# A change to a kernel

A Trainium2 kernel in raw Bass. Each change is traced through the code before it is run; then its result is given, and at the end why.

## The inputs

The reference program's inputs, by name, type and shape:

~~~text
x: float32 [3125, 128]
src: int32 [53125]
dst: int32 [53125]
edge_attr_32: float32 [53125, 32]
L0_gnn_Wq: float32 [128, 128]
L0_gnn_bq: float32 [128]
L0_gnn_Wk: float32 [128, 128]
L0_gnn_bk: float32 [128]
L0_gnn_Wv: float32 [128, 128]
L0_gnn_bv: float32 [128]
L0_gnn_We: float32 [32, 8]
L0_gnn_be: float32 [8]
L0_gnn_Wo: float32 [128, 128]
L0_gnn_bo: float32 [128]
L1_gnn_W: float32 [128, 128]
L1_gnn_b: float32 [128]
~~~

## The kernel

This version passes the check below. Parts that the changes do not touch are left out, as marked.

~~~python
from contextlib import ExitStack
import numpy as np
import concourse.bass as bass
# ... lines 4 to 9 stand in the diff
AX_X = mybir.AxisListType.X
P = 128
N = 3125
NT = 25
NPAD = NT * P
E = 53125
T = 13
GE = P * T
GROUPS = -(-E // GE)
H = 8
DH = 16
D = 128
EF = 32
C = H * (DH + 1)
# ... lines 24 to 28 left out
HI, LO = 50, 64
# ... lines 30 to 35 left out
        self.nc, self.eng, self.sem, self.base, self.k = nc, eng, sem, base, 0
    def mark(self, ins):
        self.k += 1
        ins.then_inc(self.sem, 1)
    def sync(self):
        self.eng.wait_ge(self.sem, self.base + self.k)
    def then(self, ins):
        self.mark(ins)
        self.eng.wait_ge(self.sem, self.base + self.k)
    def check(self, total):
        assert self.k == total, (self.k, total)
def wait_apart(eng, sem, value, passed):
    if not isinstance(value, int):
        value = eng.to_reg(value)
    eng.wait_ge(*passed)
    eng.wait_ge(sem, value)
# ... lines 52 to 57 stand in the diff
NN = 2
NE1 = 1
NN1 = 13
def rsqrt(link, y, v, t):
    nc_v = link.nc.vector
    link.then(nc_v.tensor_scalar(y.bitcast(I32), v.bitcast(I32), 1, None, ALU.logical_shift_right))
    link.then(nc_v.tensor_scalar(y.bitcast(I32), y.bitcast(I32), -1.0, float(0x5F3759DF), ALU.mult, ALU.add))
    for _ in range(3):
# ... lines 66 to 72 stand in the diff
    x2_tab = nc.dram_tensor("x2_tab", (NPAD, D + 1), F32, kind="Internal").ap()
    hs_tab = nc.dram_tensor("hs_tab", (NPAD, D), F32, kind="Internal").ap()
    dinv_tab = nc.dram_tensor("dinv_tab", (NPAD, 1), F32, kind="Internal").ap()
    od_tab = nc.dram_tensor("od_tab", (NPAD, 1), F32, kind="Internal").ap()
# ... lines 77 to 79 left out
    with ExitStack() as ctx:
        def sb(name, shape, dt=F32):
            return ctx.enter_context(nc.sbuf_tensor(name, shape, dt))
        def pb(name, shape, dt=F32):
            return ctx.enter_context(nc.psum_tensor(name, shape, dt))
        def sem(name):
            return ctx.enter_context(nc.semaphore(name))
        ident = sb("ident", [P, P])
        iota = sb("iota", [P, P])
        imj = sb("imj", [P, P])
# ... lines 90 to 96 left out
        be_s = sb("be_s", [1, H])
        wo_s = sb("wo_s", [P, D])
# ... lines 99 to 105 left out
        first_i = sb("first_i", [P, GROUPS], I32)
        first_f = sb("first_f", [P, GROUPS])
        base_f = sb("base_f", [P, GROUPS])
        base_i = sb("base_i", [P, GROUPS], I32)
        delta = sb("delta", [P, GROUPS])
        ofirst = sb("ofirst", [P, GROUPS])
        dloc = sb("dloc", [P, GROUPS, T])
        fwd_reset = sb("fwd_reset", [P, GROUPS, T])
        bwd_reset = sb("bwd_reset", [P, GROUPS, T])
        fwd_reset8 = sb("fwd_reset8", [P, GROUPS, H, T])
        bwd_reset8 = sb("bwd_reset8", [P, GROUPS, H, T])
# ... lines 117 to 128 left out
        xt = sb("xt", [P, NT, D + 1])
# ... lines 130 to 137 left out
        idx = sb("idx", [P, 2, T], I32)
# ... lines 139 to 141 left out
        kv = sb("kv", [P, 2, T, 2 * D])
        S = sb("S", [P, 2, T, P])
        ST = sb("ST", [P, 2, T, P])
        prod = sb("prod", [P, 2, 4, D])
# ... lines 146 to 159 left out
        shift = sb("shift", [P, 2, P])
        R = sb("R", [P, 2, C + 1])
        fb = sb("fb", [P, H])
        rden = sb("rden", [P, H])
# ... lines 164 to 172 left out
        ss_t = sb("ss_t", [P, NT])
        dinv_t = sb("dinv_t", [P, NT])
        sm = sb("sm", [P, 8, NT])
        rat = sb("rat", [P, NT])
# ... lines 177 to 188 stand in the diff
        e_query = kv[:, 0, 0, 0:D]
        e_kv = kv[:, 0, 1, :]
        e_old = kv[:, 0, 2, 0:SC]
        e_new = kv[:, 0, 3, 0:SC]
        e_prod = kv[:, 0, 4, 0:D]
        same_dst, same_src, far_dst, dst_rep, src_rep = [ST[:, 0, i, :] for i in range(5)]
        sc_rep = S[:, 0, 0:H, :]
        sc_seen = S[:, 1, 0:H, :]
        e_wv = wv[:, 0, :]
# ... lines 198 to 205 stand in the diff
        ps_s = [pb(f"ps_s{i}", [P, 512]) for i in range(2)]
        ps_b = pb("ps_b", [P, 512])
        ps_r = pb("ps_r", [P, 512])
        ps_c = pb("ps_c", [P, 512])
        ps_f = pb("ps_f", [P, 512])
        p_bias = ps_c[:, 384:384 + HT]
        p_v1 = ps_b[0:H, 128:256]
        p_c1 = ps_b[:, 256:256 + H]
        p_v2 = ps_b[0:H, 288:416]
        p_c2 = ps_b[:, 416:416 + H]
        p_rc = ps_c[:, 0:C + 1]
        p_fb = ps_c[:, 256:256 + H]
        s_in = sem("s_in")
# ... lines 219 to 238 left out
        s_tab = [sem(f"s_tab{i}") for i in range(2)]
# ... lines 240 to 287 left out
        s_b1d = sem("s_b1d")
        s_hs = sem("s_hs")
# ... lines 290 to 295 left out
        s_odl = sem("s_odl")
        s_dvst = sem("s_dvst")
        s_odw = sem("s_odw")
        s_faults = sem("s_faults")
# ... lines 300 to 305 stand in the diff
        s_agg1 = sem("s_agg1")
        s_R1 = sem("s_R1")
        s_ss1 = sem("s_ss1")
        s_zz1 = sem("s_zz1")
# ... lines 310 to 321 left out
        (s_e_blank1, s_e_init1, s_e_idx1, s_e_put1, s_e_rep1, s_e_repT1, s_e_same1, s_e_sum1, s_e_new1, s_e_own1) = (
            s_dfac, s_fac, s_facd, s_z, s_p, s_wv, s_agg, s_agg1, s_rc, s_R)
        s_e_got1 = s_g1
        (s_n_got1, s_n_z1, s_n_ss1, s_n_norm1, s_n_th1, s_n_y1, s_n_put1, s_n_own1) = (
            s_xw1[0], s_zz1, s_ss1, s_norm1, s_th1, s_y1, s_yst, s_d1)
# ... lines 327 to 332 stand in the diff
            return bank[:, i % 4 * D:(i % 4 + 1) * D]
        def known(g):
            return isinstance(g, int)
        def orderly(eng, passed):
            wait_apart(eng, s_orderly, 1, passed)
            return eng.to_reg(eng.value_load(orderly_i[0:1, 0:1], min_val=0, max_val=1))
        @block.sync
        def _(sp):
            for c in range(NT // PCH):
                rows = slice(PCH * c, PCH * c + PCH)
                sp.dma_start(xt[:, rows, 0:D], node_rows(x)[:, rows, :]).then_inc(s_xin[c], 16)
            for dst, src in ((wqkv_s[:], wqkv), (bqkv_s[:], bqkv.partition_broadcast(P)), (ident[:], ident_in)):
                sp.dma_start(dst, src).then_inc(s_w, 16)
            for dst, src in ((iota[:], iota_in), (imj[:], imj_in),
# ... lines 347 to 353 stand in the diff
            for k in range(4):
                sp.dma_start(we4[EF * k:EF * k + EF, H * k:H * k + H], we).then_inc(s_in, 16)
            for c in range(NT // PCH):
                sp.wait_ge(s_qkv, PCH * (c + 1))
                rows = slice(PCH * c, PCH * c + PCH)
                sp.dma_start(node_rows(q_tab)[:, rows, :], qkv[:, c % 2, :, 0:D]).then_inc(s_tab[c % 2], 16)
                sp.dma_start(node_rows(kv_tab)[:, rows, :], qkv[:, c % 2, :, D:3 * D]).then_inc(s_tab[c % 2], 16)
# ... lines 361 to 363 left out
            sp.dma_start(line[:], line_tab.partition_broadcast(H)).then_inc(s_line, 16)
            sp.wait_ge(s_base, 1)
            sp.wait_ge(s_tab[0], 32 * 3)
            sp.wait_ge(s_tab[1], 32 * 2)
            def base_of(g):
                return sp.value_load(base_i[0:1, g:g + 1] if known(g) else base_i[0:1, bass.ds(g, 1)],
                                     min_val=0, max_val=N - P)
            def load_edges(g, b):
                if not (known(g) and g < 2):
                    wait_apart(sp, s_bias, g - 1, (s_base, 1))
                sp.dma_start(attr_s[:, b, 0:3, :],
                             attr[bass.ds(g, 1), 0:3 * P, :].rearrange("o (k p) e -> p (o k) e", p=P)).then_inc(s_attr[b], 16)
                sp.dma_start(attr_s[0:EF, b, 3, :],
                             attr[bass.ds(g, 1), 3 * P:T * EF, :].rearrange("o p e -> p (o e)")).then_inc(s_attr[b], 16)
# ... lines 378 to 380 left out
                sp.dma_start(qwin[:, b, :], q_tab[bass.ds(w, P), :]).then_inc(s_qwin[b], 16)
            def load_nodes(g, b):
# ... lines 383 to 385 left out
                sp.dma_start(xwin[:, b, 0:D], x[bass.ds(w, P), :]).then_inc(s_xwin[b], 16)
            def store_nodes(g, b):
# ... lines 388 to 391 left out
                sp.dma_start(x2_tab[bass.ds(w, P), :], x2[:, b, :]).then_inc(s_x2st, 16)
            in_order = orderly(sp, (s_base, 1))
            with sp.If_eq(in_order, 1):
# ... lines 395 to 399 left out
                sp.dma_start(x2_tab[N:NPAD, :], zero_rows[:]).then_inc(s_pad, 16)
# ... lines 401 to 463 left out
            with sp.Else():
# ... lines 465 to 468 left out
                def node_tile(n, rows=P):
                    sp.dma_start(e_old[:, 0:D], sum_tab[bass.ds(n * P, P), :]).then_inc(s_n_got1, 16)
                    sp.dma_start(xwin[:, 0, 0:D], x2_tab[bass.ds(n * P, P), 0:D]).then_inc(s_n_got1, 16)
                    sp.dma_start(xwin[:, 0, D:D + 1], dinv_tab[bass.ds(n * P, P), :]).then_inc(s_n_got1, 16)
                    wait_apart(sp, s_n_y1, n + 1, (s_base, 1))
                    sp.dma_start(out[bass.ds(n * P, rows), :], y_out[0:rows, 0, :]).then_inc(s_n_put1, 16)
# ... lines 475 to 479 left out
        def _(pool):
            nc.gpsimd.memset(we4[:], 0.0).then_inc(s_pool0, 1)
            pool.wait_ge(s_tab[0], 32 * 3)
            pool.wait_ge(s_tab[1], 32 * 2)
            def at(j):
                return bass.IndirectOffsetOnAxis(ap=e_idx[:, j:j + 1], axis=0)
            def gather(g, b):
                wait_apart(pool, s_idx, g + 1, (s_tab[0], 32 * 3))
                if not (known(g) and g < 2):
                    wait_apart(pool, s_wv, g - 1, (s_tab[0], 32 * 3))
                for c, (t0, t1) in enumerate(CH):
                    for t in range(t0, t1):
                        pool.indirect_dma_start(out=kv[:, b, t, :], out_offset=None, in_=kv_tab,
                                                in_offset=bass.IndirectOffsetOnAxis(ap=idx[:, b, t:t + 1], axis=0))\
# ... lines 494 to 501 left out
            with pool.Else():
                pool.wait_ge(s_e_init, 16 * (NT + 1))
                with pool.Fori(0, TILES) as k:
                    wait_apart(pool, s_e_idx, 2 * k + 2, (s_tab[0], 32 * 3))
                    for i, (rows, tab, j) in enumerate(((e_query, q_tab, 0), (e_kv, kv_tab, 1), (e_old, state_tab, 0),
                                                        (e_od[:, 0:1], od_tab, 1))):
                        pool.indirect_dma_start(out=rows, out_offset=None, in_=tab, in_offset=at(j)).then_inc(s_e_got[i], 16)
                    wait_apart(pool, s_e_new, k + 1, (s_tab[0], 32 * 3))
                    pool.indirect_dma_start(out=state_tab, out_offset=at(0), in_=e_new, in_offset=None).then_inc(s_e_put[0], 16)
# ... lines 511 to 530 stand in the diff
                    wait_apart(pool, s_e_idx1, 2 * k + 2, (s_tab[0], 32 * 3))
                    pool.indirect_dma_start(out=e_kv[:, 0:D], out_offset=None, in_=hs_tab, in_offset=at(1)).then_inc(s_e_got1[0], 16)
                    pool.indirect_dma_start(out=e_old[:, 0:D], out_offset=None, in_=sum_tab, in_offset=at(0))\
                        .then_inc(s_e_got1[1], 16)
                    wait_apart(pool, s_e_new1, k + 1, (s_tab[0], 32 * 3))
                    pool.indirect_dma_start(out=sum_tab, out_offset=at(0), in_=e_new[:, 0:D], in_offset=None)\
                        .then_inc(s_e_put1, 16)
        @block.vector
        def _(dve):
# ... lines 540 to 547 left out
            def set_idx(g, b, ready):
                V.tensor_copy(idx[:, b, :], src_i[:, g, :] if known(g) else
                              src_i[:, bass.ds(g, 1), :].rearrange("p g t -> p (g t)")).then_inc(ready, 1)
# ... lines 551 to 568 left out
            def norm_tile(i):
                if i >= 4:
                    dve.wait_ge(s_xnT, i - 3)
                V.tensor_scalar(xn[:, i % 4, :], xt[:, i, 0:D], mv[:, i, 0:1], rs_a[:, i:i + 1],
                                ALU.subtract, ALU.mult).then_inc(s_xn, 1)
            def qkv_tile(i):
                c = i // PCH
                dve.wait_ge(s_qkvp, i + 1)
                if i % PCH == 0 and c >= 2:
                    dve.wait_ge(s_tab[c % 2], 32 * (c // 2))
                V.tensor_tensor(qkv[:, c % 2, i % PCH, :], ps_q[i % 2][:, 0:3 * D], bqkv_s[:],
# ... lines 580 to 586 stand in the diff
                norm_tile(i + 3)
                qkv_tile(i)
            GT3 = [P, GROUPS, T]
            pre.then(V.tensor_copy(first_f[:], first_i[:]))
            pre.then(V.tensor_scalar(base_f[:], first_f[:], float(N - P), None, ALU.min))
            V.tensor_copy(base_i[:], base_f[:]).then_inc(s_base, 1)
            pre.mark(V.memset(delta[:, 0:1], 0.0))
            pre.mark(V.tensor_tensor(delta[:, 1:], base_f[:, 1:], base_f[:, :-1], ALU.subtract))
# ... lines 595 to 600 stand in the diff
            pre.mark(V.tensor_tensor(checks[:, c1_:c2_], dst_i[:, :, 0], before_i[:], ALU.is_lt))
            pre.mark(V.scalar_tensor_tensor(out=checks[:, c2_:c3].rearrange("p (g t) -> p g t", g=GROUPS), in0=dloc[:],
# ... lines 603 to 609 stand in the diff
                    norm_tile(i + 3)
                qkv_tile(i)
                if i == 8:
                    dve.wait_ge(s_faultsT, 1)
                    pre.then(V.tensor_reduce(faults_row[:, 0:1], ps_b[0:1, 0:P], AX_X, ALU.add))
                    V.tensor_scalar(orderly_i[:], faults_row[:, 0:1], 0.5, None, ALU.is_lt).then_inc(s_orderly, 1)
            pre.mark(V.tensor_tensor(ofirst[:], first_f[:], base_f[:], ALU.subtract))
# ... lines 617 to 624 left out
            V.tensor_scalar(nloc[:], dloc[:], -1.0, None, ALU.mult).then_inc(s_nloc, 1)
# ... lines 626 to 630 left out
            def col(tile, g):
                return tile[:, g:g + 1] if known(g) else tile[:, bass.ds(g, 1)]
            def col3(tile, g):
                return (tile[:, g:g + 1, :] if known(g) else tile[:, bass.ds(g, 1), :]).rearrange("p g t -> p (g t)")
            def one_hots(g, b, used, ready, t0=0):
                if not (known(g) and g < 2):
                    dve.wait_ge(used, g - 1)
                V.tensor_scalar(shift[:, b, :], imj[:], col(delta, g), None, ALU.is_equal).then_inc(ready, 1)
                V.tensor_tensor(S[:, b, t0:T, :], col3(dloc, g)[:, t0:T].unsqueeze(2).to_broadcast([P, T - t0, P]),
                                iota[:].unsqueeze(1).to_broadcast([P, T - t0, P]), ALU.is_equal).then_inc(ready, 1)
            one_hots(0, 0, None, s_S, TA)
            dve.wait_ge(s_partT, 1)
            V.tensor_copy(part_rows[0:GROUPS, :], ps_b[0:GROUPS, 0:P]).then_inc(s_partrow, 1)
            V.tensor_copy(part_rows[GROUPS:, :], ps_b[GROUPS:2 * GROUPS, 0:P][:, ::-1]).then_inc(s_partrow, 1)
# ... lines 645 to 652 left out
            def source_one_hots(g, b):
                if not (known(g) and g < 2):
                    dve.wait_ge(s_hist, g - 1)
                for oh, part, m in ((oh_hi, hi_f, HI), (oh_lo, lo_f, LO)):
                    V.tensor_tensor(oh[:, b], col3(part, g).unsqueeze(1).to_broadcast([P, m, T]),
                                    rep_hi[:, 0:m, :], ALU.is_equal).then_inc(s_oh, 1)
            def add_counts(g):
# ... lines 660 to 662 left out
                V.tensor_tensor(od_s[:], od_s[:], ps_f[0:HI, 3 * D:3 * D + LO], ALU.add).then_inc(s_od, 1)
# ... lines 664 to 759 left out
            def step(g, b, edges=True, nodes=True, more=True, far=True):
                A = Steps(nc, dve, s_dA, NA * g)
# ... lines 762 to 830 left out
            def node_tile(n):
# ... lines 832 to 836 left out
                V.tensor_tensor(agn[:].rearrange("p (h d) -> p h d", h=H), old3[:, :, 0:DH],
                                rden[:].unsqueeze(2).to_broadcast([P, H, DH]), ALU.mult).then_inc(s_n_agn, 1)
                dve.wait_ge(s_n_o, n + 1)
                V.tensor_tensor(x2[:, 0, 0:D], ps_f[:, D:2 * D], e_kv[:, 0:D], ALU.add).then_inc(s_n_x2, 1)
                V.tensor_copy(x2[:, 0, D:D + 1], e_old[:, H + C:SC]).then_inc(s_n_x2, 1)
                st.check(NN)
            def edge_tile1(k):
# ... lines 844 to 846 left out
                V.tensor_scalar(same_dst, ps_s[0][:, 0:P], e_ids[:, 0:1], None, ALU.is_equal).then_inc(s_e_same1, 1)
# ... lines 848 to 850 left out
                V.tensor_tensor(e_new[:, 0:D], e_old[:, 0:D], ps_r[:, 0:D], ALU.add).then_inc(s_e_new1, 1)
                dve.wait_ge(s_e_put1, 16 * k + 16)
            def node_tile1(n):
# ... lines 854 to 863 left out
                V.scalar_tensor_tensor(out=y_out[:, 0, :], in0=agn[:], scalar=a_, in1=xwin[:, 0, 0:D],
                                       op0=ALU.mult, op1=ALU.add).then_inc(s_n_y1, 1)
                st.check(NN1)
            in_order = orderly(dve, (s_tab[0], 32))
            with dve.If_eq(in_order, 1):
# ... lines 869 to 874 left out
                step(GROUPS - 1, 1, more=False, far=False)
                step(GROUPS, 0, edges=False)
            with dve.Else():
# ... lines 878 to 881 left out
                V.memset(od_t[:], 0.0).then_inc(s_e_blank, 1)
                dve.wait_ge(s_e_init, 16 * (NT + 1))
                with dve.Fori(0, TILES) as k:
# ... lines 885 to 895 stand in the diff
            M_.then(V.tensor_tensor(v2[:, 1, :], xt[:, :, D], od_t[:], ALU.add))
            M_.then(V.tensor_scalar(v2[:, 1, :], v2[:, 1, :], 1.0, None, ALU.max))
            rsqrt(M_, y2[:], v2[:], t2[:])
            V.tensor_copy(dinv_t[:], y2[:, 1, :]).then_inc(s_dinv, 1)
            for i in range(NT):
                if i >= 4:
                    dve.wait_ge(s_xn2T, i - 3)
                V.tensor_scalar(xn[:, i % 4, :], xt[:, i, 0:D], mv[:, i, 0:1], y2[:, 0, i:i + 1],
                                ALU.subtract, ALU.mult).then_inc(s_xn2, 1)
# ... lines 905 to 923 left out
            M_.then(V.scalar_tensor_tensor(out=t_, in0=lnv[:], scalar=-0.5, in1=ser, op0=ALU.mult, op1=ALU.add))
            M_.then(V.scalar_tensor_tensor(out=t_, in0=nc_, scalar=SERIES_BELOW, in1=t_, op0=ALU.is_lt, op1=ALU.mult))
            M_.then(V.scalar_tensor_tensor(out=at_, in0=lnv[:], scalar=0.5, in1=t_, op0=ALU.mult, op1=ALU.add))
            M_.then(V.tensor_tensor(a_, at_, y_, ALU.mult))
            M_.then(V.tensor_tensor(a_, a_, y2[:, 1, :], ALU.mult))
            dve.wait_ge(s_h1, NT)
            for i in range(NT):
                dve.wait_ge(s_b1d, i + 1)
                V.scalar_tensor_tensor(out=hs_t[:, i, :], in0=h1_of(i), scalar=a_[:, i:i + 1], in1=b1d[:, i % 2, :],
# ... lines 933 to 949 stand in the diff
                V.tensor_tensor(nrm[:], ss[:], y_, ALU.mult).then_inc(s_norm1, 1)
                dve.wait_ge(s_th1, g + 1)
                st.then(V.tensor_scalar(a_, y_, 1e15, th[:], ALU.min, ALU.mult))
                if not (known(g) and g < 2):
                    dve.wait_ge(s_yst, 16 * (g - 1))
# ... lines 955 to 970 stand in the diff
                    edge_tile1(k)
                with dve.Fori(0, NT) as n:
                    node_tile1(n)
        @block.scalar
        def _(act):
            A = nc.scalar
            for i in range(NT):
                act.wait_ge(s_xnT, i + 1)
# ... lines 979 to 985 stand in the diff
                if 0 in chunks and not (known(g) and g < 2):
                    act.wait_ge(s_agg, g - 1)
                for c in chunks:
                    t0, t1 = CH[c]
                    for t in range(t0, t1):
                        A.activation(S[:, b, t, :], iota[:], ACT.Abs, bias=nloc[:, g, t:t + 1] if known(g) else
                                     nloc[:, bass.ds(g, 1), t:t + 1].rearrange("p g t -> p (g t)")).then_inc(s_Sab, 1)
                    act.wait_ge(s_Sab, TA * g + t1)
                    A.activation(S[:, b, t0:t1, :], S[:, b, t0:t1, :], ACT.Relu, bias=1.0, scale=-1.0).then_inc(s_Sa, 1)
            def turn_copies(g, b, chunks):
                if 0 in chunks and not (known(g) and g < 2):
                    act.wait_ge(s_qt, NCH * (g - 1))
                for c in chunks:
# ... lines 999 to 1001 left out
                    A.copy(ST[:, b, t0:t1, :].rearrange("p t e -> p (t e)"), ps_s[c % 2][:, 0:w]).then_inc(s_st, 1)
            def agg_copy(g):
# ... lines 1004 to 1006 left out
                A.copy(agT[:], ps_f[:, 0:D]).then_inc(s_agT, 1)
            def edge_part(g, b):
                act.wait_ge(s_dfac, g + 1)
                A.activation(fac[:], dfac[:], ACT.Exp).then_inc(s_fac, 1)
# ... lines 1011 to 1030 left out
            for h in range(H):
                A.copy(fwd_reset8[:, :, h, :], fwd_reset[:]).then_inc(s_reset8, 1)
                A.copy(bwd_reset8[:, :, h, :], bwd_reset[:, :, ::-1]).then_inc(s_reset8, 1)
# ... lines 1034 to 1042 left out
            with act.Else():
                with act.Fori(0, TILES) as k:
                    wait_apart(act, s_e_z, 2 * k + 2, (s_reset, 2))
                    A.activation(e_exp[:], e_exp[:], ACT.Exp).then_inc(s_e_exp, 1)
                with act.Fori(0, NT) as n:
                    wait_apart(act, s_n_agTp, n + 1, (s_reset, 2))
                    A.copy(agT[:], ps_f[:, 0:D]).then_inc(s_n_agT, 1)
            for i in range(NT):
# ... lines 1051 to 1053 left out
                A.activation(hT[:, i % 2, :], turned[i % 2][:, 0:D], ACT.Relu).then_inc(s_h2T, 1)
            act.wait_ge(s_dinv, 1)
            for i in range(2):
                A.activation(b1d[:, i, :], b1_s[:], ACT.Copy, scale=dinv_t[:, i:i + 1]).then_inc(s_b1d, 1)
            act.wait_ge(s_nc, 1)
            A.activation(lnv[:], rat[:], ACT.Ln, bias=1.0).then_inc(s_ln, 1)
            for i in range(2, NT):
                act.wait_ge(s_hs, i - 1)
                A.activation(b1d[:, i % 2, :], b1_s[:], ACT.Copy, scale=dinv_t[:, i:i + 1]).then_inc(s_b1d, 1)
            def norm_part(g):
                act.wait_ge(s_zz1, g + 1)
# ... lines 1065 to 1076 stand in the diff
                    A.activation(hsq[:, 0, :], agn[:], ACT.Square, accum_out=ss[:]).then_inc(s_n_ss1, 1)
                    wait_apart(act, s_n_norm1, n + 1, (s_reset, 2))
                    A.activation(th[:], nrm[:], ACT.Tanh).then_inc(s_n_th1, 1)
        @block.tensor
        def _(pe):
            M = nc.tensor
            pe.wait_ge(s_w, 16 * 3)
            def turn_tile(i):
# ... lines 1085 to 1087 left out
                M.transpose(ps_s[i % 2][:, 0:D], xn[:, i % 4, :], ident[:]).then_inc(s_xnT, 1)
            turn_tile(0)
            for i in range(NT):
                if i + 1 < NT:
                    turn_tile(i + 1)
                pe.wait_ge(s_hT, i + 1)
                if i >= 2:
# ... lines 1095 to 1101 stand in the diff
            M.transpose(ps_b[0:2 * GROUPS, 0:P], part_reset[:].rearrange("p k g -> p (k g)"), ident[:]).then_inc(s_partT, 1)
            def turn(g, b, chunks):
                for c in chunks:
# ... lines 1105 to 1109 left out
                    if not (known(g) and g == 0 and c < 2):
                        pe.wait_ge(s_st, NCH * g + c - 1)
                    for t in range(t0, t1):
                        mm = M.transpose(ps_s[c % 2][:, (t - t0) * P:(t - t0 + 1) * P], S[:, b, t, :], ident[:])
                    mm.then_inc(s_stp, 1)
            def bias(g, b, parts):
                if 0 in parts:
# ... lines 1117 to 1119 left out
                    pe.wait_ge(s_attr[b], 32 * ((g - b) // 2 + 1) if known(g) else (g + (2 - b)) * 16)
                for k in parts:
                    r, w = (P, 4 * H) if k < 3 else (EF, H)
                    mm = M.matmul(p_bias[:, 4 * H * k:4 * H * k + w], attr_s[0:r, b, k, :], we4[0:r, 0:w],
                                  start=False, stop=k == 3)
                if 3 in parts:
                    mm.then_inc(s_bias, 1)
            def query(g, b, chunks):
                if 0 in chunks:
                    pe.wait_ge(s_qwin[b], 16 * ((g - b) // 2 + 1) if known(g) else (g + (2 - b)) * 8)
                for c in chunks:
# ... lines 1131 to 1134 left out
                    for t in range(t0, t1):
                        mm = M.matmul(ps_q[c % 2][:, (t - t0) * D:(t - t0 + 1) * D], ST[:, b, t, :], qwin[:, b, :],
                                      start=True, stop=True)
                    mm.then_inc(s_qt, 1)
            def window_sums(g, b, bias_read=True):
                pe.wait_ge(s_wv, g + 1)
                for t in range(T):
                    mm = M.matmul(ps_r[:, 0:C + 1], S[:, b, t, :], wv[:, t, :], start=(t == 0), stop=(t == T - 1))
                mm.then_inc(s_agg, 1)
# ... lines 1144 to 1149 left out
                M.matmul(p_fb, isf[:], facd[:], start=True, stop=True).then_inc(s_rc, 1)
            def step(g, b, edges=True, nodes=True, more=True):
# ... lines 1152 to 1155 left out
                if edges:
# ... lines 1157 to 1159 left out
                    for t in range(T):
                        mm = M.matmul(ps_f[0:HI, 3 * D:3 * D + LO], oh_hi[:, b, :, t], oh_lo[:, b, :, t],
# ... lines 1162 to 1180 left out
                if nodes:
# ... lines 1182 to 1185 left out
                    M.matmul(ps_f[:, D:2 * D], agT[:], wo_s[:], start=False, stop=True).then_inc(s_o, 1)
# ... lines 1187 to 1204 left out
            with pe.Else():
                past = (s_part, 1)
                with pe.Fori(0, TILES) as k:
                    wait_apart(pe, s_e_rep, 2 * k + 2, past)
                    M.transpose(ps_s[0][:, 0:P], dst_rep, ident[:])
                    M.transpose(ps_s[0][:, P:2 * P], src_rep, ident[:]).then_inc(s_e_repT, 1)
                    wait_apart(pe, s_e_attr, 16 * k + 16, past)
                    M.matmul(ps_b[:, 0:H], ones_row[:], be_s[:], start=True, stop=False)
                    M.matmul(ps_b[:, 0:H], e_attr, we4[0:EF, 0:H], start=False, stop=True).then_inc(s_e_bias, 1)
                    wait_apart(pe, s_e_sc, k + 1, past)
                    for h in range(H):
                        mm = M.transpose(ps_q[h // 4][:, h % 4 * P:(h % 4 + 1) * P], sc_rep[:, h, :], ident[:])
                    mm.then_inc(s_e_scT, 1)
                    wait_apart(pe, s_e_wv, 2 * k + 2, past)
                    M.matmul(ps_r[:, 0:C + 1], same_dst, e_wv, start=True, stop=True)
                    M.matmul(ps_r[:, C + 1:C + 2], same_src, e_wv[:, C:C + 1], start=True, stop=True).then_inc(s_e_sum, 1)
                with pe.Fori(0, NT) as n:
                    wait_apart(pe, s_n_agn, n + 1, past)
                    M.transpose(ps_f[:, 0:D], agn[:], ident[:]).then_inc(s_n_agTp, 1)
                    wait_apart(pe, s_n_agT, n + 1, past)
                    M.matmul(ps_f[:, D:2 * D], ones_row[:], bo_s[:], start=True, stop=False)
                    M.matmul(ps_f[:, D:2 * D], agT[:], wo_s[:], start=False, stop=True).then_inc(s_n_o, 1)
            def turn_node(i):
# ... lines 1228 to 1230 left out
                M.transpose(turned[i % 2][:, 0:D], xn[:, i % 4, :], ident[:]).then_inc(s_xn2T, 1)
            turn_node(0)
            for i in range(NT):
                if i + 1 < NT:
# ... lines 1235 to 1254 stand in the diff
                    M.transpose(ps_s[0][:, 0:P], dst_rep, ident[:]).then_inc(s_e_repT1, 1)
                    wait_apart(pe, s_e_same1, k + 1, past)
                    wait_apart(pe, s_e_got1[0], 16 * k + 16, past)
                    M.matmul(ps_r[:, 0:D], same_dst, e_kv[:, 0:D], start=True, stop=True).then_inc(s_e_sum1, 1)
def kernel(**inputs):
    import concourse.bacc as _bacc
    from concourse.bass_utils import run_bass_kernel_spmd as _run
    a = {k: np.ascontiguousarray(v) for k, v in inputs.items()}
    def filled(v, rows, value=0):
        full = np.full((rows,) + v.shape[1:], value, v.dtype)
        full[:len(v)] = v
# ... lines 1266 to 1271 stand in the diff
    before = np.concatenate([np.full(1, -1, np.int32), runs[:-1, T - 1]]).reshape(GROUPS, P).T
    after = np.concatenate([runs[1:, 0], np.full(1, -1, np.int32)]).reshape(GROUPS, P).T
    attr = filled(a["edge_attr_32"], GROUPS * GE).reshape(GROUPS, P, T * EF).transpose(0, 2, 1)
    rows, cols = np.indices((P, P)).astype(np.float32)
    ins = {
        "x": filled(a["x"], NPAD),
        "src_t": lanes(src).reshape(P, GROUPS * T),
# ... lines 1279 to 1284 stand in the diff
        "we": a["L0_gnn_We"], "be": a["L0_gnn_be"][None, :],
        "wo": a["L0_gnn_Wo"], "bo": a["L0_gnn_bo"][None, :],
        "w1t": a["L1_gnn_W"].T, "b1": a["L1_gnn_b"][None, :],
        "ident_in": np.eye(P, dtype=np.float32), "iota_in": cols, "imj_in": rows - cols,
# ... lines 1289 to 1293 left out
    out = nc.dram_tensor("out", (N, D), F32, kind="ExternalOutput").ap()
    build(nc, out=out, **aps)
    r = _run(nc, [{f"in_{k}": v for k, v in ins.items()}], core_ids=[0])
    return r.results[0]["out"]
~~~

## The check

Each version is built for the chip and then run in the instruction-level simulator with its race detector on. The run must end, and the outputs must be finite and agree with the reference within bounds. A version can fail by a data race, a semaphore race, a deadlock, NaN or inf, wrong values, a read of memory that it has not written, or a refusal by the build. The simulator fills memory that was never written with NaN and refuses most reads of bytes that still belong to an earlier tile.

## Change 1, to the kernel above

~~~diff
--- before.py
+++ after.py
@@ -4,6 +4,7 @@
 from concourse import mybir
 F32 = mybir.dt.float32
 BF16 = mybir.dt.bfloat16
+F16 = mybir.dt.float16
 I32 = mybir.dt.int32
 ALU = mybir.AluOpType
 ACT = mybir.ActivationFunctionType
@@ -52,6 +53,10 @@
 NA = 11
 NB = 5
 N1 = 13
+DG = GROUPS // 2
+W = 16
+BANKS = [(0, 4), (4, 8), (8, 12), (12, 16), (16, 20), (20, 24), (24, NT)]
+ROUND = 12582912.0
 SC = H + C + 1
 TILES = GROUPS * T
 NE = 14
@@ -66,7 +71,7 @@
         link.then(nc_v.tensor_tensor(t, y, y, ALU.mult))
         link.then(nc_v.scalar_tensor_tensor(out=t, in0=t, scalar=-0.5, in1=v, op0=ALU.mult, op1=ALU.mult))
         link.then(nc_v.scalar_tensor_tensor(out=y, in0=t, scalar=1.5, in1=y, op0=ALU.add, op1=ALU.mult))
-def build(nc, x, src_t, dst_t, dst_before, dst_after, dst_first, attr, wqkv, bqkv, we, be, wo, bo, w1t, b1,
+def build(nc, x, src_t, dst_t, dst_before, dst_after, dst_first, dst_run, src_run, run_first, attr, wqkv, bqkv, we, be, wo, bo, w1t, b1,
           ident_in, iota_in, imj_in, out):
     q_tab = nc.dram_tensor("q_tab", (NPAD, D), F32, kind="Internal").ap()
     kv_tab = nc.dram_tensor("kv_tab", (NPAD, 2 * D), F32, kind="Internal").ap()
@@ -177,12 +182,31 @@
         lnv = sb("lnv", [P, NT])
         b1d = sb("b1d", [P, 2, D])
         hs_t = qkv[:].rearrange("p a c d -> p (a c d)")[:, 0:NT * D].rearrange("p (n d) -> p n d", d=D)
-        y_out = sb("y_out", [P, 2, D])
+        y_out = b1d
         ss = sb("ss", [P, 1])
         sm1 = sb("sm1", [P, 4])
         th = sb("th", [P, 1])
         nrm = sb("nrm", [P, 1])
-        checks = prod[:].rearrange("p a t d -> p (a t d)")[:, 0:2 * GROUPS * T + GROUPS + 2]
+        src_run_i = sb("src_run_i", [P, DG, T], I32)
+        run_row = sb("run_row", [P, DG, T])
+        run_base_i = sb("run_base_i", [P, DG, T], I32)
+        def place(tile, at, n=DG * T):
+            return tile[:, at * DG * T:at * DG * T + n]
+        def runs(words):
+            return words.rearrange("p (g t) -> p g t", g=DG)
+        early = S[:, 1].rearrange("p t e -> p (t e)")
+        run_first_i = runs(place(early, 0)).bitcast(I32)
+        dst_run_i = runs(place(early, 1)).bitcast(I32)
+        run_base = runs(place(early, 2))
+        late = bwd_reset8[:].rearrange("p g h t -> p (g h t)")
+        src_hi = runs(place(late, 0))
+        src_key = runs(place(late, 1))
+        iota_key = place(late, 2, NT * W // 2).bitcast(F16)
+        zeros_b = place(late, 3, 256)[0:1, :].bitcast(BF16)
+        oh_key = ST[:].rearrange("p a t e -> p (a t e)").bitcast(BF16)[:, 0:T * NT * W].rearrange("p (t k) -> p t k", t=T)
+        oh_node = fwd_reset8[:].rearrange("p g h t -> p (g h t)").bitcast(BF16)[:, 0:T * P].rearrange("p (t k) -> p t k", t=T)
+        counts = xt[:, :, 0:D]
+        checks = S[:, 0].rearrange("p t e -> p (t e)")[:, 0:2 * GROUPS * T + GROUPS + 2 + DG * T]
         faults = sb("faults", [P, 1])
         faults_row = sb("faults_row", [1, P])
         orderly_i = sb("orderly_i", [1, 1], I32)
@@ -198,8 +222,7 @@
         e_attr = attr_s[0:EF, 0, 3, :]
         e_idx = sb("e_idx", [P, 2], I32)
         e_ids = sb("e_ids", [P, 2])
-        e_sc = sb("e_sc", [P, H])
-        e_max = sb("e_max", [P, H])
+        e_sc, e_max = fb, rden
         e_exp = sb("e_exp", [P, 2, H])
         e_od = sb("e_od", [P, 2])
         ps_q = [pb(f"ps_q{i}", [P, 512]) for i in range(2)]
@@ -300,6 +323,10 @@
         s_faultsT = sem("s_faultsT")
         s_orderly = sem("s_orderly")
         s_idx1 = sem("s_idx1")
+        s_shift1 = sem("s_shift1")
+        s_ohr = sem("s_ohr")
+        s_cnt = sem("s_cnt")
+        s_cntc = sem("s_cntc")
         s_xw1 = [sem(f"s_xw1{i}") for i in range(2)]
         s_g1 = [sem(f"s_g1{i}") for i in range(2)]
         s_S1 = sem("s_S1")
@@ -327,6 +354,7 @@
         block = ctx.enter_context(nc.Block())
         def node_rows(tab):
             return tab.rearrange("(p n) d -> p n d", n=NT)
+        count_banks = [ps_q[0], ps_q[1], ps_s[0], ps_s[1], ps_b, ps_c, ps_f]
         turned = [ps_f, ps_c]
         def h1_of(i):
             bank = [ps_q[0], ps_q[1], ps_s[0], ps_s[1], ps_b, ps_r, turned[1]][i // 4]
@@ -347,7 +375,11 @@
                              (dst_i[:].rearrange("p g t -> p (g t)"), dst_t),
                              (src_i[:].rearrange("p g t -> p (g t)"), src_t),
                              (before_i[:], dst_before), (after_i[:], dst_after),
-                             (first_i[:], dst_first.partition_broadcast(P)), (be_s[:], be), (wo_s[:], wo),
+                             (first_i[:], dst_first.partition_broadcast(P)),
+                             (dst_run_i, dst_run.rearrange("p (g t) -> p g t", g=DG)),
+                             (src_run_i[:].rearrange("p g t -> p (g t)"), src_run),
+                             (place(early, 0).bitcast(I32), run_first.partition_broadcast(P)),
+                             (be_s[:], be), (wo_s[:], wo),
                              (bo_s[:], bo), (w1_s[:], w1t), (b1_s[:], b1.partition_broadcast(P))):
                 sp.dma_start(dst, src).then_inc(s_in, 16)
             sp.wait_ge(s_pool0, 1)
@@ -511,20 +543,20 @@
                     pool.indirect_dma_start(out=od_tab, out_offset=at(1), in_=e_od[:, 1:2], in_offset=None)\
                         .then_inc(s_e_put[1], 16)
             pool.wait_ge(s_hsst, 16 * (NT // PCH))
-            def gather1(g, b):
-                wait_apart(pool, s_idx1, g + 1, (s_tab[0], 32 * 3))
-                if not (known(g) and g < 2):
-                    wait_apart(pool, s_agg1, g - 1, (s_tab[0], 32 * 3))
+            def gather1(n, j):
+                wait_apart(pool, s_idx1, n + 1, (s_tab[0], 32 * 3))
+                if not (known(n) and n < 2):
+                    wait_apart(pool, s_agg1, 2 * n - 2, (s_tab[0], 32 * 3))
                 for t in range(T):
-                    pool.indirect_dma_start(out=kv[:, b, t, 0:D], out_offset=None, in_=hs_tab,
-                                            in_offset=bass.IndirectOffsetOnAxis(ap=idx[:, b, t:t + 1], axis=0))\
-                        .then_inc(s_g1[b], 16)
+                    pool.indirect_dma_start(out=kv[:, j, t, 0:D], out_offset=None, in_=hs_tab,
+                                            in_offset=bass.IndirectOffsetOnAxis(ap=idx[:, j, t:t + 1], axis=0))\
+                        .then_inc(s_g1[j], 16)
             with pool.If_eq(in_order, 1):
                 gather1(0, 0)
                 gather1(1, 1)
-                with pool.Fori(1, GROUPS // 2) as n:
-                    gather1(2 * n, 0)
-                    gather1(2 * n + 1, 1)
+                with pool.Fori(1, DG // 2) as m:
+                    gather1(2 * m, 0)
+                    gather1(2 * m + 1, 1)
             with pool.Else():
                 pool.wait_ge(s_e_init1, 16 * NT)
                 with pool.Fori(0, TILES) as k:
@@ -580,7 +612,7 @@
                                 ALU.add).then_inc(s_qkv, 1)
             for i in range(3):
                 norm_tile(i)
-            dve.wait_ge(s_in, 16 * 16)
+            dve.wait_ge(s_in, 16 * 19)
             set_idx(0, 0, s_idx)
             set_idx(1, 1, s_idx)
             for i in range(3):
@@ -595,6 +627,13 @@
             pre.mark(V.tensor_tensor(dloc[:], dst_i[:], base_f[:].unsqueeze(2).to_broadcast(GT3), ALU.subtract))
             pre.sync()
             pre.then(V.tensor_scalar(fwd_mask[:], dst_i[:], float(N), None, ALU.is_lt))
+            pre.mark(V.tensor_tensor(run_base, run_first_i, base_f[:, ::2].unsqueeze(2).to_broadcast([P, DG, T]),
+                                     ALU.subtract))
+            pre.then(V.tensor_tensor(run_row[:], dst_run_i, base_f[:, ::2].unsqueeze(2).to_broadcast([P, DG, T]),
+                                     ALU.subtract))
+            pre.then(V.tensor_scalar(run_base, run_base, float(P - W), None, ALU.min))
+            pre.mark(V.tensor_copy(run_base_i[:], run_base))
+            pre.then(V.tensor_tensor(run_row[:], run_row[:], run_base, ALU.subtract))
             c0, c1_, c2_, c3 = 0, GROUPS * (T - 1), GROUPS * T, 2 * GROUPS * T
             pre.mark(V.tensor_tensor(checks[:, c0:c1_].rearrange("p (g t) -> p g t", g=GROUPS),
                                      dst_i[:, :, 1:], dst_i[:, :, :-1], ALU.is_lt))
@@ -603,7 +642,10 @@
                                             scalar=float(P - 1), in1=fwd_mask[:], op0=ALU.is_gt, op1=ALU.mult))
             pre.mark(V.tensor_scalar(checks[:, c3:c3 + GROUPS], delta[:], float(P), None, ALU.is_gt))
             pre.mark(V.tensor_scalar(checks[:, c3 + GROUPS:c3 + GROUPS + 1], base_f[:, 0:1], 0.0, None, ALU.is_gt))
-            pre.then(V.tensor_scalar(checks[:, c3 + GROUPS + 1:], base_f[:, GROUPS - 1:], float(N - P), None, ALU.is_lt))
+            c4 = c3 + GROUPS + 2
+            pre.mark(V.tensor_scalar(checks[:, c4:].rearrange("p (g t) -> p g t", g=DG), run_row[:], float(W - 1), None,
+                                     ALU.is_gt))
+            pre.then(V.tensor_scalar(checks[:, c3 + GROUPS + 1:c4], base_f[:, GROUPS - 1:], float(N - P), None, ALU.is_lt))
             V.tensor_reduce(faults[:], checks, AX_X, ALU.add).then_inc(s_faults, 1)
             for i in range(3, NT):
                 if i + 3 < NT:
@@ -885,11 +927,20 @@
                     edge_tile(k)
                 with dve.Fori(0, NT) as n:
                     node_tile(n)
-            set_idx(0, 0, s_idx1)
-            set_idx(1, 1, s_idx1)
-            one_hots(0, 0, None, s_S1)
-            one_hots(1, 1, None, s_S1)
             M_ = Steps(nc, dve, s_dM, 0)
+            set_idx(1, 0, s_idx1)
+            set_idx(3, 1, s_idx1)
+            M_.then(V.tensor_scalar(src_hi, src_run_i[:], -(NT // 2), 1.0 / NT, ALU.add, ALU.mult))
+            M_.then(V.tensor_scalar(src_hi, src_hi, ROUND, None, ALU.add))
+            M_.then(V.tensor_scalar(src_hi, src_hi, ROUND, None, ALU.subtract))
+            M_.then(V.scalar_tensor_tensor(out=src_key, in0=src_hi, scalar=-float(NT), in1=src_run_i[:],
+                                           op0=ALU.mult, op1=ALU.add))
+            M_.then(V.scalar_tensor_tensor(out=src_key, in0=src_key, scalar=float(W), in1=run_row[:],
+                                           op0=ALU.mult, op1=ALU.add))
+            for k in range(0, NT * W, P):
+                w = min(P, NT * W - k)
+                M_.mark(V.tensor_scalar(iota_key[:, k:k + w], iota[:, 0:w], float(k), None, ALU.add))
+            M_.then(V.memset(zeros_b, 0.0))
             stats(M_, s_x2l)
             dve.wait_ge(s_odl, 16)
             M_.mark(V.tensor_scalar(v2[:, 0, :], mv[:, :, 1], EPS_LN, None, ALU.add))
@@ -933,17 +984,35 @@
                                        op0=ALU.mult, op1=ALU.add).then_inc(s_hs, 1)
             V.memset(R[:, 1, :], 0.0).then_inc(s_R1, 1)
             v_, y_, t_, a_ = [sm1[:, i:i + 1] for i in range(4)]
-            def out_rows(g, b, more=True):
+            def shift1(g, b):
+                if not (known(g) and g < 2):
+                    dve.wait_ge(s_agg1, g - 1)
+                V.tensor_scalar(shift[:, b, :], imj[:], col(delta, g), None, ALU.is_equal).then_inc(s_shift1, 1)
+            def one_hots1(n, j):
+                V.tensor_tensor(S[:, j], col3(dloc, 2 * n + 1).unsqueeze(2).to_broadcast([P, T, P]),
+                                iota[:].unsqueeze(1).to_broadcast([P, T, P]), ALU.is_equal).then_inc(s_S1, 1)
+            def run_one_hots(n):
+                if not (known(n) and n == 0):
+                    dve.wait_ge(s_cnt, n)
+                for t in range(T):
+                    V.tensor_scalar(oh_key[:, t, :], iota_key, run_col(src_key, n, t), None, ALU.is_equal).then_inc(s_ohr, 1)
+                    V.tensor_scalar(oh_node[:, t, :], iota[:], run_col(src_hi, n, t), None, ALU.is_equal).then_inc(s_ohr, 1)
+            def run_col(tile, n, t):
+                flat_ = tile.rearrange("p g t -> p (g t)")
+                return flat_[:, n * T + t:n * T + t + 1] if known(n) else flat_[:, bass.ds(n * T + t, 1)]
+            def out_rows(g, b, n=None, j=None, more=True, far=True):
                 st = Steps(nc, dve, s_d1, N1 * g)
                 dve.wait_ge(s_agg1, g + 1)
-                V.tensor_copy(R[:, b, 0:D], [ps_r, ps_c][b][:, 0:D]).then_inc(s_R1, 1)
+                V.tensor_copy(R[:, b, 0:D], ps_r[:, 0:D]).then_inc(s_R1, 1)
                 dve.wait_ge(s_R1, g + 2)
-                dve.wait_ge(s_xw1[b], 32 * ((g - b) // 2 + 1) if known(g) else (g + (2 - b)) * 16)
+                dve.wait_ge(s_xw1[b], 16 * (g + 2 - b))
                 V.tensor_scalar(agn[:], R[:, b, 0:D], xwin[:, b, D:D + 1], None, ALU.mult).then_inc(s_zz1, 1)
                 if more:
-                    one_hots(g + 2, b, s_agg1, s_S1)
-                    dve.wait_ge(s_g1[b], 16 * T * ((g - b) // 2 + 1) if known(g) else (g + (2 - b)) * (8 * T))
-                    set_idx(g + 2, b, s_idx1)
+                    shift1(g + 2, b)
+                if n is not None and far:
+                    one_hots1(n + 2, j)
+                    dve.wait_ge(s_g1[j], 8 * T * (n + 2 - j))
+                    set_idx(2 * n + 5, j, s_idx1)
                 dve.wait_ge(s_ss1, g + 1)
                 st.then(V.tensor_scalar(v_, ss[:], 1e-30, None, ALU.max))
                 rsqrt(st, y_, v_, t_)
@@ -955,16 +1024,25 @@
                 V.scalar_tensor_tensor(out=y_out[:, b, :], in0=agn[:], scalar=a_, in1=xwin[:, b, 0:D],
                                        op0=ALU.mult, op1=ALU.add).then_inc(s_y1, 1)
                 st.check(N1)
+            def pair(n, j, more=True, far=True):
+                if more:
+                    run_one_hots(n + 1)
+                out_rows(2 * n, 0, more=more)
+                out_rows(2 * n + 1, 1, n, j, more=more, far=far)
             with dve.If_eq(in_order, 1):
-                out_rows(0, 0)
-                out_rows(1, 1)
-                with dve.Fori(1, GROUPS // 2 - 1) as n:
-                    out_rows(2 * n, 0)
-                    out_rows(2 * n + 1, 1)
-                out_rows(GROUPS - 2, 0, more=False)
-                out_rows(GROUPS - 1, 1, more=False)
+                run_one_hots(0)
+                shift1(0, 0)
+                shift1(1, 1)
+                one_hots1(0, 0)
+                one_hots1(1, 1)
+                pair(0, 0)
+                pair(1, 1)
+                with dve.Fori(1, DG // 2 - 1) as m:
+                    pair(2 * m, 0)
+                    pair(2 * m + 1, 1)
+                pair(DG - 2, 0, far=False)
+                pair(DG - 1, 1, more=False, far=False)
             with dve.Else():
-                dve.wait_ge(s_S1, 4)
                 V.memset(e_new, 0.0).then_inc(s_e_blank1, 1)
                 dve.wait_ge(s_e_init1, 16 * NT)
                 with dve.Fori(0, TILES) as k:
@@ -979,7 +1057,7 @@
                 if i >= 2:
                     act.wait_ge(s_qkvp, i - 1)
                 A.activation(hT[:, i % 2, :], ps_s[i % 2][:, 0:D], ACT.Relu).then_inc(s_hT, 1)
-            act.wait_ge(s_in, 16 * 16)
+            act.wait_ge(s_in, 16 * 19)
             for t in range(T):
                 A.copy(be_r[:, t, :], be_s[:]).then_inc(s_ber, 1)
             def one_hots(g, b, chunks):
@@ -1065,12 +1143,20 @@
                 A.activation(hsq[:, 0, :], agn[:], ACT.Square, accum_out=ss[:]).then_inc(s_ss1, 1)
                 act.wait_ge(s_norm1, g + 1)
                 A.activation(th[:], nrm[:], ACT.Tanh).then_inc(s_th1, 1)
+            def count_copies(n):
+                act.wait_ge(s_cnt, n + 1)
+                if not (known(n) and n == 0):
+                    act.wait_ge(s_agg1, 2 * n - 1)
+                for (h0, h1), bank in zip(BANKS, count_banks):
+                    A.copy(counts[:, h0:h1, :], bank[:, 0:(h1 - h0) * P].rearrange("p (h e) -> p h e", e=P)).then_inc(s_cntc, 1)
             with act.If_eq(in_order, 1):
-                norm_part(0)
-                norm_part(1)
-                with act.Fori(1, GROUPS // 2) as n:
+                count_copies(0)
+                with act.Fori(0, DG - 1) as n:
                     norm_part(2 * n)
+                    count_copies(n + 1)
                     norm_part(2 * n + 1)
+                norm_part(GROUPS - 2)
+                norm_part(GROUPS - 1)
             with act.Else():
                 with act.Fori(0, NT) as n:
                     wait_apart(act, s_n_z1, n + 1, (s_reset, 2))
@@ -1095,7 +1181,7 @@
                     pe.wait_ge(s_qkv, i - 1)
                 M.matmul(ps_q[i % 2][:, 0:3 * D], hT[:, i % 2, :], wqkv_s[:], start=True, stop=True).then_inc(s_qkvp, 1)
                 if i == 6:
-                    pe.wait_ge(s_in, 16 * 16)
+                    pe.wait_ge(s_in, 16 * 19)
                     pe.wait_ge(s_faults, 1)
                     M.transpose(ps_b[0:1, 0:P], faults[:], ident[:]).then_inc(s_faultsT, 1)
             pe.wait_ge(s_part, 1)
@@ -1235,20 +1321,53 @@
                     turn_node(i + 1)
                 pe.wait_ge(s_h2T, i + 1)
                 M.matmul(h1_of(i), hT[:, i % 2, :], w1_s[:], start=True, stop=True).then_inc(s_h1, 1)
-            def sums(g, b):
-                pe.wait_ge(s_S1, 2 * g + 2)
-                pe.wait_ge(s_g1[b], 16 * T * ((g - b) // 2 + 1) if known(g) else (g + (2 - b)) * (8 * T))
-                bank = [ps_r, ps_c][b]
+            def count(n):
+                if not (known(n) and n == 0):
+                    pe.wait_ge(s_cntc, len(BANKS) * n)
+                for (h0, h1), bank in zip(BANKS, count_banks):
+                    M.matmul(bank[:, 0:(h1 - h0) * P], zeros_b[:, 0:P], zeros_b[:, 0:(h1 - h0) * P], start=True, stop=False)
                 for t in range(T):
-                    M.matmul(bank[:, 0:D], S[:, b, t, :], kv[:, b, t, 0:D], start=(t == 0), stop=False)
-                pe.wait_ge(s_R1, g + 1)
-                M.matmul(bank[:, 0:D], shift[:, b, :], R[:, 1 - b, 0:D], start=False, stop=True).then_inc(s_agg1, 1)
+                    if t % 4 == 0:
+                        pe.wait_ge(s_ohr, 2 * T * n + 2 * min(t + 4, T))
+                    c = n * T + t
+                    row = pe.value_load(run_base_i[:].rearrange("p g t -> p (g t)")[0:1, c:c + 1] if known(n) else
+                                        run_base_i[:].rearrange("p g t -> p (g t)")[0:1, bass.ds(c, 1)],
+                                        min_val=0, max_val=P - W)
+                    for (h0, h1), bank in zip(BANKS, count_banks):
+                        mm = M.matmul(bank[:, 0:(h1 - h0) * P].rearrange("p (h e) -> p h e", e=P)[:, :, bass.ds(row, W)],
+                                      oh_node[:, t, :], oh_key[:, t, h0 * W:h1 * W], start=False, stop=t == T - 1)
+                mm.then_inc(s_cnt, 1)
+            def carried(g, b):
+                pe.wait_ge(s_shift1, g + 1)
+                M.matmul(ps_r[:, 0:D], shift[:, b, :], R[:, 1 - b, 0:D], start=False, stop=True).then_inc(s_agg1, 1)
+            def counted_sums(n):
+                pe.wait_ge(s_cntc, len(BANKS) * (n + 1))
+                pe.wait_ge(s_R1, 2 * n + 1)
+                for i in range(NT):
+                    M.matmul(ps_r[:, 0:D], counts[:, i, :], hs_t[:, i, :], start=(i == 0), stop=False)
+                carried(2 * n, 0)
+            def gathered_sums(n, j):
+                pe.wait_ge(s_S1, n + 1)
+                pe.wait_ge(s_g1[j], 8 * T * (n + 2 - j))
+                pe.wait_ge(s_R1, 2 * n + 2)
+                for t in range(T):
+                    M.matmul(ps_r[:, 0:D], S[:, j, t, :], kv[:, j, t, 0:D], start=(t == 0), stop=False)
+                carried(2 * n + 1, 1)
+            def pair(n, j, more=True):
+                counted_sums(n)
+                if more:
+                    count(n + 1)
+                gathered_sums(n, j)
             with pe.If_eq(in_order, 1):
-                sums(0, 0)
-                sums(1, 1)
-                with pe.Fori(1, GROUPS // 2) as n:
-                    sums(2 * n, 0)
-                    sums(2 * n + 1, 1)
+                pe.wait_ge(s_hs, NT)
+                count(0)
+                pair(0, 0)
+                pair(1, 1)
+                with pe.Fori(1, DG // 2 - 1) as m:
+                    pair(2 * m, 0)
+                    pair(2 * m + 1, 1)
+                pair(DG - 2, 0)
+                pair(DG - 1, 1, more=False)
             with pe.Else():
                 with pe.Fori(0, TILES) as k:
                     wait_apart(pe, s_e_rep1, 2 * k + 2, past)
@@ -1266,6 +1385,8 @@
         return full
     def lanes(v):
         return v.reshape(GROUPS, P, T).transpose(1, 0, 2)
+    def in_runs(v):
+        return v.reshape(DG, 2, T, P)[:, 0]
     src = filled(a["src"], GROUPS * GE, N)
     dst = filled(a["dst"], GROUPS * GE, N)
     runs = dst.reshape(GROUPS * P, T)
@@ -1279,6 +1400,9 @@
         "dst_t": lanes(dst).reshape(P, GROUPS * T),
         "dst_before": before, "dst_after": after,
         "dst_first": dst[::GE][None, :],
+        "dst_run": in_runs(dst).transpose(2, 0, 1).reshape(P, DG * T),
+        "src_run": in_runs(src).transpose(2, 0, 1).reshape(P, DG * T),
+        "run_first": in_runs(dst)[:, :, 0].reshape(1, DG * T),
         "attr": attr,
         "wqkv": np.concatenate([a["L0_gnn_Wq"], a["L0_gnn_Wk"], a["L0_gnn_Wv"]], axis=1),
         "bqkv": np.concatenate([a["L0_gnn_bq"], a["L0_gnn_bk"], a["L0_gnn_bv"]])[None, :],
~~~

### Trace

1. Inventory, in diff order.
- Constants: `DG`=16, `W`=16, `BANKS` (six spans of 4 and one of 1), `ROUND`. `build` takes three new inputs.
- SBUF: `y_out` becomes `b1d`. New `src_run_i`, `run_row`, `run_base_i`. Views `early` on `S[:,1]`, `late` on `bwd_reset8`, `oh_key` on `ST`, `oh_node` on `fwd_reset8`, `counts` on `xt`. `checks` moves to `S[:,0]`. `e_sc, e_max = fb, rden`.
- Four semaphores, and `count_banks` over seven PSUM banks.
- SP: three more loads, with `s_in` at 16*19.
- Pool: `gather1` takes odd groups only.
- DVE: run bases, a new check, source keys, new layer-1 loops.
- ACT: `count_copies`. PE: `count`, `counted_sums`, `gathered_sums`.
- Host: `in_runs` and its three arrays.

2. Sizes. GE=1664, GROUPS=32, DG*T=208. `checks` takes 832+34+208=1074 words of 1664. `early` ends at 624 of 1664. In `late` (3328 words), keys take 0..416, `iota_key` 416..616, `zeros_b` 624..880, all disjoint. `oh_key` needs 5200 bf16 of 6656; `oh_node` needs 1664 of 6656. Everything fits. New tiles add 2496 bytes per partition; dropping `y_out` and the two small tiles returns 1088. The total cannot be formed from the printed lines.

3. Are the new inputs loaded before use? Three entries join the `s_in` list, so 16 becomes 19, and the three printed waits all say 16*19. `run_base` and the first `run_row` are followed by `then`, which waits for both. The minimum is another `then`; the copy to `run_base_i` and the final subtraction are covered by the next `then`. The check on `run_row` therefore reads finished data, and the last `then` covers every mark before the reduction.

4. Could padding trip `run_row > 15` falsely? Padding starts at edge 53125, while group 31 starts at 51584 and is odd. `in_runs` keeps even groups only, the last ending at 51584, so no padded edge enters. A run is 128 sorted edges at a mean of 17 per node, about 8 nodes, and a wider run sends the kernel to its fallback. `min(first-base,112)+15` is at most 127, inside the bank view.

5. Is the scratch overwritten too early or late? ACT's layer-0 one-hots use `nloc`, which DVE writes after waiting `s_faultsT`, hence after the `checks` reduction. DVE's own writes of `S` come later still. `bwd_reset8` is filled by ACT. DVE consumes it in the ordered branch; the fallback waits on exponentials that ACT issues after those fills. Layer-1 keys come after either branch. `ST` is rewritten after `dve.wait_ge(s_h1, NT)` and all `s_b1d` waits, past its PE readers and ACT writers.

6. Key arithmetic: (src-12)/25 lies between q-0.48 and q+0.48, so adding and removing ROUND in separate fp32 writes gives q=floor(src/25). The key is (src-25q)*16+row, at most 399, exact in fp16. `node_rows` puts node 25p+n at partition p, slot n, matching `counts[:, i, :]` and `hs_t[:, i, :]`. All are separated by `M_.then`; the four `iota_key` marks are covered by the memset's `then`.

7. PSUM accumulation. Each bank first receives a bf16 K=1 zero product with `start=True` over every column later used. The Trainium skill's PSUM page says this clears the bank's bits over written quadrants and sets those of the written columns. Later `start=False` windows thus add onto zero, including untouched columns. Widths are 512 at most and 128 for `ps_f`. The output window is [P,4,16] against 64 moving columns, the same element count; whether the builder insists on equal rank is not shown.

8. Is `count` ordered? PE waits `s_hs` 25, so DVE has read every h1 bank and `hs_t` is complete. For n=0, `s_ohr` waits are 8, 16, 24, 26, against 26 increments. For n=1 the final one is 52. DVE rewrites the one-hots only at `s_cnt >= n`. ACT copies after `s_cnt >= n+1`; PE clears banks again only after `s_cntc >= 7n`. `run_base_i` is read behind an `s_ohr` wait from the same DVE queue, so the load is ordered.

9. Can ACT overwrite `counts` too early? `count_copies(n)` waits `s_agg1 >= 2n-1`. Group 2n-2 supplies increment 2n-1 and is the last reader. For n=1 that is 1, for n=15 it is 29. Copy 0 writes over `xt`, whose DVE readers finished before `s_hs` reached 25. Closed.

10. One bank `ps_r` now serves all sums. Group 2n waits `s_R1 >= 2n+1`: the memset plus 2n copies, so group 2n-1 was evacuated. Group 2n+1 waits 2n+2, so group 2n was evacuated. `R[1-b]` holds the preceding group in both cases. DVE overwrites `R[b]` after `s_agg1 >= g+1`, beyond its reader at g-1. `shift1(g+2)` also waits g+1.

11. Gather slots. For n=0, j=0, `8*T*(n+2-j)` is 208=16*13; n=1, j=1 gives 208; n=2, j=0 gives 416. Slot reuse at n=2 waits `s_agg1 >= 2`, which group 1 supplies. `set_idx(2n+5)` follows the gather wait and names group 2(n+2)+1. At n=13 it is group 31. Pool runs n=0..15, and the consumers run 0, 1, 2..13, 14, 15.

12. Is there a cycle? PE sums group 0, then needs one-hots for run 1, which DVE issues first in `pair(0)` with `s_cnt >= 1` already met. ACT's copy 0 releases the banks. Group 0 reaches DVE and `norm_part(0)`, then copy 1 follows count 1, and that count needs nothing from `norm_part(1)`. In the middle (n=6) the same order holds. ACT's loop ends at n=14 with copy 15; groups 30 and 31 follow. No cycle.

13. `y_out = b1d`: DVE has consumed all 25 bias tiles before the first output, and ACT's last write was awaited through `s_b1d`. From g=2 the `s_yst` wait guards the slot. Layer-1 loads wait `16*(g+2-b)`: 32 at g=0, 64 at g=2, equal to the former counts.

14. Padded `hs_t` partitions enter the product with zero counts, so they must be finite. `x2_tab[N:NPAD]` is zeroed and degrees are clamped at 1; some of the logarithm lines are left out, though row 3125 already went through the same zero-weight product by gathering.

15. Forecast: no fault follows from the printed lines. The riskiest new access is PE's write to seven reused banks at register-held offsets. It is closed by `pe.wait_ge(s_cntc, len(BANKS) * n)`, the `s_hs` wait, and the zero product. Left over are SBUF space, the builder's view of the 3-D output, and omitted users of the aliased tiles. A pass is expected.

Verdict before the run: it passes the check (chance of passing: 77 in 100).

### Result

The version passed the check.

## Why change 1 passed

A near version failed with a data race:

~~~text
PsumBankConflict: PSUM bank conflict (core 0): DVE READ(ps_q0) and the earlier PE WRITE(ps_q0) both use PSUM bank 0, partitions 0-31, and nothing orders them: the earlier instruction is PE instruction #2215 and engine DVE is only synchronized with PE instructions through #2214.
Prior Instruction I-5608 :  PE Matmult out=[dt.float32@ps_q0_set:[[512, 128], [1, 512]]] in=[dt.bfloat16@bwd_reset8_set+1248:[[6656, 1], [1, 512]], dt.bfloat16@bwd_reset8_set+1248:[[6656, 1], [1, 128]]] start_tensor_calc=True stop_tensor_calc=False tile_size=(32, 128) tile_position=(0, 0) 
[cut]
~~~

From that version to this one:

~~~diff
--- before.py
+++ after.py
@@ -1360,6 +1360,6 @@
                 gathered_sums(n, j)
             with pe.If_eq(in_order, 1):
+                pe.wait_ge(s_hs, NT)
                 count(0)
-                pe.wait_ge(s_hs, NT)
                 pair(0, 0)
                 pair(1, 1)
~~~

The riskiest point is the start of `count(0)`. Its seven zero products use `count_banks`, and six of those banks (`ps_q[0]`, `ps_q[1]`, `ps_s[0]`, `ps_s[1]`, `ps_b`, `ps_c`) still hold layer-1 results until DVE reads them through `h1_of(i)` for `hs_t`.

In `count`, `s_cntc` is skipped for n = 0, and the first `s_ohr` wait comes after the zero products. Only `pe.wait_ge(s_hs, NT)` ahead of `count(0)` holds them back: all 25 reads must have completed.

The near version put that wait after `count(0)`. Its message names the PE write to `ps_q0`, I-5608, with both inputs at `bwd_reset8_set+1248` in bfloat16 and `stop_tensor_calc=False`: the first zero product. The other party is a DVE read of `ps_q0`, most likely the `h1_of(i)` read, since its instruction is not printed. DVE had waited for PE only through #2214, the instruction before the product.

The rule comes from the message: accesses by two engines to one bank and partitions need an order. The Trainium skill's PSUM page likewise requires a guard per bank and quadrant. A product issued too early could also replace h1 with zeros.

On a chip. No chip run of this version is shown, and a pass in the simulator leaves that open.

The trace in hindsight. The forecast was right. Step 8 decided it: `s_hs` at 25 means every h1 bank has been read, and the message shows the race when that wait comes later. The recounts hold: `s_ohr` at 8, 16, 24, 26 and 52 at the end of n = 1, `s_cntc` at 7n, gather waits 208, 208, 416. The pass settles, for the build and simulator, the doubts of step 2 on space and step 7 on the three-dimensional output. Steps 5 and 14 rested partly on left-out lines; the pass agrees with them.

To carry over. When a new accumulation reuses PSUM banks that an earlier phase still reads, check that the wait for the last read precedes the bank-clearing matmul itself, including on the first trip where a loop's reuse wait is skipped.
